# A change to a kernel

A Trainium2 kernel in raw Bass. Each change is traced through the code before it is run; then its result is given, and at the end why.

## The inputs

The reference program's inputs, by name, type and shape:

~~~text
x: float32 [8, 512, 256]
ctx_1024: float32 [8, 1024, 256]
mask_1xSxS2_ff0: float32 [1, 512, 1024]
g_xattn: float32 [2]
g_ffn: float32 [2]
L0_xattn_cos: float32 [1024, 32]
L0_xattn_sin: float32 [1024, 32]
L0_xattn_ln_lat_g: float32 [256]
L0_xattn_ln_lat_b: float32 [256]
L0_xattn_ln_ctx_g: float32 [256]
L0_xattn_ln_ctx_b: float32 [256]
L0_xattn_Wq: float32 [256, 1024]
L0_xattn_Wkv: float32 [256, 2048]
L0_xattn_Wo: float32 [1024, 256]
L0_xattn_bo: float32 [256]
L0_ffn_Wq: float32 [4, 64, 256]
L0_ffn_bq: float32 [4, 64]
L0_ffn_gamma: float32 [4, 64]
L0_ffn_beta: float32 [4, 64]
L0_ffn_sk1: float32 [128, 32]
L0_ffn_sk2: float32 [128, 32]
L0_ffn_latents: float32 [4096, 64]
L0_ffn_W1: float32 [64, 128]
L0_ffn_W2: float32 [128, 512]
L1_xattn_kernel_q: float32 [1, 1, 256, 256]
L1_xattn_kernel_k: float32 [1, 1, 256, 256]
L1_xattn_kernel_v: float32 [1, 1, 256, 256]
L1_xattn_bias_q: float32 [256]
L1_xattn_bias_k: float32 [256]
L1_xattn_bias_v: float32 [256]
L1_ffn_router_DE: float32 [256, 8]
L1_ffn_w_in_shared_FD: float32 [512, 256]
L1_ffn_w_out_shared_DF: float32 [256, 512]
L1_ffn_w_swiglu_FD: float32 [512, 256]
L1_ffn_w_in_eDF: float32 [8, 256, 512]
L1_ffn_w_swiglu_eDF: float32 [8, 256, 512]
L1_ffn_w_out_eFD: float32 [8, 512, 256]
~~~

## The kernel

This version passes the check below. Parts that the changes do not touch are left out, as marked.

~~~python
from contextlib import ExitStack
import numpy as np
import concourse.bass as bass
import concourse.mybir as mybir
from concourse.alu_op_type import AluOpType as ALU
F32 = mybir.dt.float32
U32 = mybir.dt.uint32
F32R = mybir.dt.float32r
ACT = mybir.ActivationFunctionType
AX = mybir.AxisListType
P = 128
BATCH, SEQ, DIM, CTX = 8, 512, 256, 1024
HEADS, DHEAD = 16, 64
INNER = HEADS * DHEAD
DC = DIM // P
XT = SEQ // P
# ... lines 17 to 32 left out
POOL_TILES = KT // 2
# ... lines 34 to 61 left out
def rope_attention(nc, sh, d):
    MISC = attention_misc()
    NM = len(MISC)
    with ExitStack() as ctx:
        def sb(name, shape, dtype=F32):
            return ctx.enter_context(nc.sbuf_tensor("s1_" + name, shape, dtype))
        def sem(name):
            return ctx.enter_context(nc.semaphore(name))
# ... lines 70 to 75 left out
        ctxT = sb("ctxT", [P, DC, CTX])
        x_in, x_acc = sb("x_in", [P, XT, DIM]), sb("x_acc", [P, XT, DIM])
        lat, latT = sb("lat", [P, XT, DIM]), sb("latT", [P, DC, SEQ])
# ... lines 79 to 97 left out
        loaded = sem("weights_loaded")
# ... lines 99 to 103 left out
        ctx_loaded, x_loaded = sem("ctx_loaded"), sem("x_loaded")
# ... lines 105 to 131 left out
        N_LOADS = 10
        MB = NM // 2
        def stop_until(eng, s, value):
            eng.wait_ge(s, value)
            eng.sem_inc(passed, 1)
# ... lines 137 to 147 left out
        def _(sp):
# ... lines 149 to 156 left out
            def pair(b, t):
# ... lines 158 to 193 left out
        def _(pool):
# ... lines 195 to 208 left out
            def x_power(b, n):
                pool.wait_ge(x_sums, 2 * b + n + 1)
                nc.gpsimd.tensor_tensor(xrs[:], xmv[:, :, 1], eps[:, 0:XT], ALU.add).then_inc(x_eps, 1)
                pool.wait_ge(x_eps, 2 * b + n + 1)
                nc.gpsimd.tensor_tensor(xrs[:], xrs[:], mhalf[:, 0:XT], ALU.pow).then_inc(x_rstd, 1)
            def rope_cos(b, t):
                for h in range(2):
                    wait_evicted(pool, b, ("k", t, h))
                nc.gpsimd.tensor_tensor(krope[:], kraw[:], cosT[:], ALU.mult).then_inc(rope_parts, 1)
            def rope_sin(b, t):
                pool.wait_ge(kswap_ready, 64 * (b * PAIRS + t + 1))
                nc.gpsimd.tensor_tensor(kswap[:], kswap[:], sinT[:], ALU.mult).then_inc(rope_parts, 1)
            def add(b, t, kt):
                count = (b * PAIRS + t) * POOL_TILES
                pool.wait_ge(exp_done, b * UNITS + t * KT + kt + 1)
                if kt == 1:
                    if t >= 1:
                        pool.wait_ge(added, (b * PAIRS + t - 1) * (KT - POOL_TILES) + 1)
                    nc.gpsimd.tensor_tensor(pool_sum[:], probs[:, 0, :], probs[:, 1, :], ALU.add).then_inc(pool_added, 2)
                else:
                    pool.wait_ge(pool_added, count + kt)
                    nc.gpsimd.tensor_tensor(pool_sum[:], pool_sum[:], probs[:, kt % PROB_SLOTS, :],
                                            ALU.add).then_inc(pool_added, 1)
            def batch(b, last):
# ... lines 233 to 237 left out
                if not last:
                    stop_until(pool, misc_ready, made(b, ("ctxT", 1, 1)))
                    stop_until(pool, x_biased, b + 1)
                    nc.gpsimd.dma_start(context[:], d["ctx"][b + 1]).then_inc(ctx_loaded, 16)
# ... lines 242 to 268 left out
        def _(act):
            nc.scalar.dma_start(gate[:], d["gates"].to_broadcast([P, 4])).then_inc(gates_in, 16)
            act.wait_ge(gates_in, 16)
            nc.scalar.activation(gate[:], gate[:], ACT.Tanh).then_inc(gates_ready, 1)
            act.wait_ge(loaded, 16 * N_LOADS)
# ... lines 274 to 332 left out
        def _(dve):
# ... lines 334 to 336 left out
            def ctx_tile_stats(b, kt):
                if kt == 0:
                    dve.wait_ge(ctx_loaded, 16 * b + 16)
# ... lines 340 to 391 left out
            def rope_sum(b, t):
                dve.wait_ge(rope_parts, 2 * (b * PAIRS + t + 1))
                nc.vector.tensor_tensor(krope[:], krope[:], kswap[:], ALU.add).then_inc(krope_ready, 1)
# ... lines 395 to 397 left out
            def add(b, i):
# ... lines 399 to 401 left out
                first = kt == POOL_TILES
                dve.wait_ge(exp_done, b * UNITS + i + 1)
                dve.wait_ge(*added_count(b, i - 1))
                nc.vector.tensor_tensor(psum[:], pool_sum[:] if first else psum[:],
                                        probs[:, i % PROB_SLOTS, :], ALU.add).then_inc(added, 1)
# ... lines 407 to 414 left out
            def normalise(b, t):
                wait_evicted(dve, b, ("den", t))
                dve.wait_ge(probs_used, b * UNITS + (t + 1) * KT)
                nc.vector.tensor_tensor(oT[:, t, :], ps_av[t % 2][:], recip[:], ALU.mult).then_inc(recip_ready, 1)
            def batch(b, last):
# ... lines 420 to 456 left out
                for m in range(XT // 2):
# ... lines 458 to 460 left out
                    nc.vector.scalar_tensor_tensor(x, ps_m[n % 2][:], gate[:, 0:1], x, ALU.mult,
                                                   ALU.add).then_inc(misc_evicted[n % 2], 1)
# ... lines 463 to 471 left out
            dve.wait_ge(loaded, 16 * N_LOADS)
# ... lines 473 to 476 left out
            nc.vector.tensor_scalar(bo[:], bo[:], gate[:, 0:1], None, ALU.mult).then_inc(tables_ready, 1)
# ... lines 478 to 484 left out
        def _(pe):
            pe.wait_ge(loaded, 16 * N_LOADS)
            pe.wait_ge(ident_ready, 1)
            def extra(b, name):
# ... lines 489 to 511 left out
                elif kind == "k":
                    _, t, h = name
                    if (t, h) == (0, 0):
                        for c in range(DC):
                            wait_evicted(pe, b, ("latT", c))
# ... lines 517 to 605 left out
class RowNorm:
    def __init__(self, nc, ctx, sh, name, sem):
        def sb(part, shape):
            return ctx.enter_context(nc.sbuf_tensor(f"{name}_{part}", shape, F32))
        self.nc, self.sh = nc, sh
# ... lines 611 to 617 left out
    def statistics(self, dve, turn, b):
        for j in range(XT):
            self.nc.vector.bn_stats(self.sums[:, j, :], self.sh.x[:, b, j, :]).then_inc(self.summed, 1)
# ... lines 621 to 625 left out
    def power(self, pool, turn):
        pool.wait_ge(self.stats, turn + 1)
        self.nc.gpsimd.tensor_tensor(self.rstd[:], self.meanvar[:, :, 1], self.sh.eps[:, 0:XT],
                                     ALU.add).then_inc(self.eps_added, 1)
# ... lines 630 to 638 left out
KEY_HEADS, D_QUERY, SUBKEYS, D_LATENT, D_HIDDEN = 4, 64, 128, 64, 128
EXPERTS = 4096
TOP = 8
PICKS = KEY_HEADS * TOP
QC = KEY_HEADS * D_QUERY // P
# ... lines 644 to 648 left out
def key_queries(nc, sh, ks, d, sem):
    with ExitStack() as ctx:
        def sb(name, shape):
            return ctx.enter_context(nc.sbuf_tensor("s2_" + name, shape, F32))
        ident = sh.ident
        norm = RowNorm(nc, ctx, sh, "s2_norm", sem)
        wq, wx = sb("wq", [P, DC, QC * P]), sb("wx", [P, DC, D_HIDDEN])
        cols = sb("cols", [P, 3, QC])
        latT, w1 = sb("latentsT", [D_LATENT, EXPERTS]), sb("w1", [D_LATENT, D_HIDDEN])
        hidden = sb("hidden", [P, 2, 4, D_HIDDEN])
        xT = sb("xT", [P, DC, SEQ])
        qT, proj = sb("qT", [P, BATCH, QC, SEQ]), sb("proj", [P, BATCH, XT, D_HIDDEN])
        qsums, qmv = sb("q_sums", [P, QC, BATCH, 6]), sb("q_meanvar", [P, QC, 2])
        qrs = sb("q_rstd", [P, QC])
        ps_t = [ctx.enter_context(nc.psum_tensor(f"s2_ps_t{c}", [P, HALF], F32)) for c in range(DC)]
# ... lines 664 to 669 stand in the diff
        q_ready, q_out = sem("s2_q_ready"), sem("s2_q_out")
        p_ready, p_out = sem("s2_proj_ready"), sem("s2_proj_out")
        q_summed, q_eps, q_rstd, steps = sem("s2_q_summed"), sem("s2_q_eps"), sem("s2_q_rstd"), sem("s2_steps")
# ... lines 673 to 691 stand in the diff
                             hidden[:, n % 2]).then_inc(hid_out[n % 2], 16)
            for s in hid_out:
                sp.wait_ge(s, 16 * ET // 8)
            with sp.Fori(0, BATCH) as b:
                sp.wait_ge(q_out, QC * (b + 1))
# ... lines 697 to 703 left out
        def _(pool):
# ... lines 705 to 707 left out
            nc.gpsimd.tensor_tensor(qrs[:], qmv[:, :, 1], sh.eps[:, 0:QC], ALU.add).then_inc(q_eps, 1)
            pool.wait_ge(q_eps, 1)
# ... lines 710 to 722 stand in the diff
                    nc.scalar.copy(xT[:, c, :], ps_t[c][:]).then_inc(t_out, 1)
                for c in range(QC):
                    act.wait_ge(q_ready, QC * b + c + 1)
# ... lines 726 to 731 left out
        def _(dve):
            def query_sums(b):
                for c in range(QC):
                    dve.wait_ge(q_out, QC * b + c + 1)
# ... lines 736 to 740 left out
            dve.wait_ge(x_rest, 16 * (BATCH - 1))
# ... lines 742 to 749 left out
            dve.wait_ge(q_summed, QC * BATCH)
            for c in range(QC):
# ... lines 752 to 754 left out
            dve.wait_ge(loaded, 16 * N_LOADS)
            nc.vector.tensor_tensor(ks.scale[:], qrs[:], cols[:, 1, :], ALU.mult).then_inc(steps, 1)
            dve.wait_ge(steps, 1)
            nc.vector.tensor_tensor(ks.shift[:], qmv[:, :, 0], ks.scale[:], ALU.mult).then_inc(steps, 1)
            dve.wait_ge(steps, 2)
# ... lines 760 to 766 stand in the diff
                for j in range(4):
                    ins = nc.tensor.matmul(ps_h[n % 2][:, j, :], latT[:, (4 * n + j) * P:(4 * n + j + 1) * P], w1[:],
# ... lines 769 to 774 stand in the diff
                        pe.wait_ge(t_out, DC * b)
                    for j in range(XT):
# ... lines 777 to 780 left out
                for m in range(QC):
                    if not first and m == 0:
                        pe.wait_ge(q_out, QC * b)
# ... lines 784 to 787 left out
                if not first:
# ... lines 789 to 797 left out
LISTS = 2 * KEY_HEADS
GROUPS = XT * KEY_HEADS
HALVES = 2 * XT
HP = PICKS // 2
MOE, FF = 8, 512
FT = FF // P
BLOCKS = (MOE + 1) * FT
LOGIT_SLOTS = 4
FIRST_HALF = 3
def half_step(n):
    u, step = divmod(n - FIRST_HALF, 4)
    return (u, step) if 0 <= u < HALVES else None
# ... lines 810 to 815 stand in the diff
        assert len(names) % 2 == 0 and before % 2 == 0
        self.names, self.before, self.no = names, before, {name: n for n, name in enumerate(names)}
# ... lines 818 to 821 left out
    def free(self, b, name):
        return (self.before + self.turn * b) // 2 + self.no[name] // 2 + 1 if isinstance(b, int) else \
            b * (self.turn // 2) + self.before // 2 + self.no[name] // 2 + 1
    def out(self, b, name):
        return self.free(b, name) + 1
# ... lines 827 to 833 stand in the diff
        names += [("q", c) for c in range(DC)] + s_[2] + s_[3]
        if with_keys:
            names += keys_of_context
        names += [("xT", 1, c) for c in range(DC)] + [("router",), ("gatesT",)]
        if with_keys:
            names += [x for j in range(XT) for x in (("accT", j), ("keys", j))]
        return names
    Order.turn = len(turn(True))
    return Order(first, 0), Order(turn(True), len(first)), Order(turn(False), len(first))
def keys_and_layer1(nc, sh, ks, d, sem):
    with ExitStack() as ctx:
        def sb(name, shape, dt=F32):
            return ctx.enter_context(nc.sbuf_tensor("s3_" + name, shape, dt))
        x_res, gate, ident = sh.x, sh.gate, sh.ident
        subkeys = sb("subkeys", [P, 4, SUBKEYS])
        wkeys = sb("wkeys", [D_HIDDEN, DIM])
        gate4 = sb("gate4", [P, 1])
        digits_i, digits = sb("digits_i", [P, TOP], mybir.dt.int32), sb("digits", [P, TOP])
        qn, proj = sb("qn", [P, QC, SEQ]), sb("proj", [P, XT, D_HIDDEN])
        scores = sb("scores", [P, 2, LISTS, SUBKEYS])
        best, best_at = sb("best", [P, XT, LISTS, TOP]), sb("best_at", [P, XT, LISTS, TOP], U32)
        pair = sb("pair_sums", [P, GROUPS, TOP, TOP])
        top, top_at = sb("top", [P, GROUPS, TOP]), sb("top_at", [P, GROUPS, TOP], U32)
        digit = sb("digit", [P, GROUPS, 2, TOP], U32)
        prod = sb("prod", [P, HP * D_HIDDEN])
        pick = prod[:].rearrange("p (n a) -> p n a", a=TOP)
        part = sb("part", [P, GROUPS, 2, TOP])
        expert, expert_at = sb("expert", [P, GROUPS, TOP]), sb("expert_at", [P, XT * PICKS], U32)
        prob, prob_sum = sb("prob", [P, GROUPS, TOP]), sb("prob_sum", [P, GROUPS])
        rows = sb("rows", [P, 2, HP, D_HIDDEN])
        dots, acts = sb("dots", [P, 2, HP]), sb("acts", [P, 2, HP])
        acc, accT = sb("acc", [P, 4, D_HIDDEN]), sb("accT", [P, 2, P])
        norm = RowNorm(nc, ctx, sh, "s3_norm", sem)
        wq, wk, wv = sb("wq", [P, DC, DIM]), sb("wk", [P, DC, DIM]), sb("wv", [P, DC, DIM])
        bq, bk, bv = sb("bq", [P, DC]), sb("bk", [P, DC]), sb("bv", [P, 2, DIM])
        maskT = sb("maskT", [P, KT, SEQ])
        ctxT = sb("ctxT", [P, DC, CTX])
# ... lines 871 to 876 left out
        w_out = sb("w_out", [P, 3, FT, DIM])
        rs, rs_top = sb("router_scores", [P, XT, MOE]), sb("router_top", [P, XT, TOP])
        rs_at = sb("router_at", [P, XT, TOP], U32)
# ... lines 880 to 884 left out
        ps_m = [ctx.enter_context(nc.psum_tensor(f"s3_ps_m{c}", [P, HALF], F32)) for c in range(2)]
# ... lines 886 to 891 stand in the diff
        q_loaded, qn_ready = sem("q_loaded"), sem("qn_ready")
        listed = sem("listed")
        steps = sem("choice_steps")
        diffs, exps = sem("prob_diffs"), sem("prob_exps")
        experts = sem("experts_known")
# ... lines 897 to 901 left out
        ctx_loaded, expert_in = sem("l1_ctx_loaded"), [sem("expert_in0"), sem("expert_in1")]
# ... lines 903 to 907 left out
        xg_ready = sem("rows_gated")
# ... lines 909 to 915 stand in the diff
            eng.wait_ge(s, value)
            eng.sem_inc(passed, 1)
        def wait_made(eng, o, b, name):
# ... lines 919 to 933 stand in the diff
            sp.dma_start(bk[:], d["l1_bk"]).then_inc(loaded, 16)
            sp.dma_start(bv[:], d["l1_bv"].unsqueeze(1).to_broadcast([P, 2, DIM])).then_inc(loaded, 16)
            sp.dma_start(w_in[:, 2], d["w_in_shared"].rearrange("(c p) n -> p c n", p=P)).then_inc(loaded, 16)
            sp.dma_start(w_sw[:, 2], d["w_sw_shared"].rearrange("(c p) n -> p c n", p=P)).then_inc(loaded, 16)
            sp.dma_start(w_out[:, 2], d["w_out_shared"].rearrange("(f p) n -> p f n", p=P)).then_inc(loaded, 16)
            sp.dma_start(maskT[:], d["maskT"].rearrange("(t p) q -> p t q", p=P)).then_inc(loaded, 16)
            def expert_weights(b, e, first):
                if not first:
                    stop_until(sp, h_used, b * BLOCKS + (e if e >= 2 else e - 1) * FT)
                s = e % 2
                sp.dma_start(w_in[:, s], d["w_in"][e].rearrange("(c p) n -> p c n", p=P)).then_inc(expert_in[s], 16)
# ... lines 945 to 956 stand in the diff
                if o is LOOP:
                    stop_until(sp, misc_made, o.made(b, ("v", KT // 2 - 1)))
                    sp.dma_start(ctxT[:], d["ctxT"][b + 1]).then_inc(ctx_loaded, 16)
# ... lines 960 to 963 left out
                for e in range(MOE):
                    if e >= 2:
                        stop_until(sp, xg_ready, MOE * b + e - 1)
                    sp.dma_start(gates_all[:, e % 2, :],
                                 d["gates_dram"][e:e + 1, :].to_broadcast([P, SEQ])).then_inc(gates_in[e % 2], 16)
                    if e >= 2:
                        expert_weights(b, e, False)
# ... lines 971 to 978 left out
        def _(pool):
            nc.gpsimd.iota(digits_i[:], pattern=[[1, TOP]], base=0, channel_multiplier=0).then_inc(consts, 1)
            pool.wait_ge(consts, 1)
# ... lines 982 to 987 stand in the diff
                        at = u * HP + k
                        nc.gpsimd.indirect_dma_start(
# ... lines 990 to 1009 stand in the diff
                act.wait_ge(q_loaded, 32 * (kb + 1))
                for c in range(QC):
                    nc.scalar.activation(qn[:, c, :], qn[:, c, :], ACT.Identity, scale=ks.scale[:, c:c + 1],
                                         bias=ks.shift[:, c:c + 1]).then_inc(qn_ready, 1)
            def take(o, b, name, kb=None):
                kind = name[0]
                wait_made(act, o, b, name)
                src = ps_m[o.bank(name)]
                if kind == "s":
                    _, j, c = name
                    if j >= 2 and c == 0:
                        act.wait_ge(listed, 2 * (XT * kb + j - 1))
                    ins = nc.scalar.copy(scores[:, j % 2, 4 * c:4 * c + 4, :].rearrange("p l k -> p (l k)"), src[:])
                elif kind == "accT":
                    ins = nc.scalar.copy(accT[:, name[1] % 2, :], src[:, 0:P])
                elif kind == "xT":
                    ins = nc.scalar.copy(xT[:, name[2], :], src[:])
                elif kind == "k":
                    _, m, h = name
                    ins = nc.scalar.activation(kp[:, m, h * HALF:(h + 1) * HALF], src[:], ACT.Relu, bias=bk[:, m:m + 1])
                elif kind == "q":
                    ins = nc.scalar.activation(qp[:, name[1], :], src[:], ACT.Relu, bias=bq[:, name[1]:name[1] + 1],
                                               scale=1.0 / 16.0)
# ... lines 1033 to 1041 stand in the diff
                nc.scalar.activation(acts[:, u % 2, :], dots[:, u % 2, :], ACT.Gelu).then_inc(gelued, 1)
            def batch(b, o):
                keys = o is LOOP
                if keys:
                    queries(b + 1)
                for name in o.names[:o.no[("q", DC - 1)] + 1 + (2 * QC if keys else 0)]:
                    if name[0] != "v":
                        take(o, b, name, b + 1)
# ... lines 1050 to 1056 left out
                if keys:
                    for m in range(DC):
                        for h in range(2):
                            take(o, b, ("k", m, h))
                    exponentials(b + 1)
                for c in range(DC):
                    take(o, b, ("xT", 1, c))
# ... lines 1064 to 1070 stand in the diff
                        if n >= 2:
                            act.wait_ge(h_ready, b * BLOCKS + n - 1)
                        nc.scalar.activation(act_in[:, n % 2, :], ps_a[n % 2][:], ACT.Silu).then_inc(a_out, 1)
                    if keys and (half := half_step(n)) and half[1] == 1:
                        gelu(b + 1, half[0])
# ... lines 1076 to 1084 stand in the diff
                    take(FIRST, 0, ("accT", u // 2))
            with act.Fori(0, BATCH - 1) as b:
                batch(b, LOOP)
            batch(BATCH - 1, LAST)
        @block.vector
        def _(dve):
# ... lines 1091 to 1097 stand in the diff
                dve.sem_inc(passed, 1)
                stop_until(dve, misc_out[o.bank(("s", j, 1))], o.out(b, ("s", j, 1)))
                for n in range(LISTS):
                    ins = nc.vector.max(best[:, j, n, :], scores[:, j % 2, n, :])
                ins.then_inc(listed, 1)
                stop_until(dve, listed, 2 * (XT * kb + j) + 1)
# ... lines 1104 to 1153 stand in the diff
                if quarter == 0:
                    dve.wait_ge(gathered[n], 16 * HP * (HALVES // 2 * kb + u // 2 + 1))
                    nc.vector.tensor_tensor(prod[:].rearrange("p (k f) -> p k f", f=D_HIDDEN), r,
                                            proj[:, u // 2, :].unsqueeze(1).to_broadcast([P, HP, D_HIDDEN]),
                                            ALU.mult).then_inc(weighed, 1)
                elif quarter == 1:
                    dve.wait_ge(weighed, done + 1)
                    nc.vector.tensor_reduce(dots[:, n, :], prod[:].rearrange("p (k f) -> p k f", f=D_HIDDEN), AX.X,
                                            ALU.add).then_inc(dotted, 1)
                elif quarter == 2:
                    dve.wait_ge(gelued, HALVES * kb + u + 1)
                    w = prob[:].rearrange("p g k -> p (g k)")[:, u * HP:(u + 1) * HP]
                    nc.vector.tensor_tensor(dots[:, n, :], acts[:, n, :], w, ALU.mult).then_inc(weighed, 1)
                    dve.wait_ge(weighed, done + 2)
                    nc.vector.tensor_tensor(r, r, dots[:, n, :].unsqueeze(2).to_broadcast([P, HP, D_HIDDEN]),
                                            ALU.mult).then_inc(weighed, 1)
                else:
                    dve.wait_ge(weighed, done + 3)
                    nc.vector.tensor_reduce(acc[:, u % 4, :], r.rearrange("p k f -> p f k"), AX.X,
                                            ALU.add).then_inc(used, 1)
            def add_keys(o, b, kb, j):
# ... lines 1175 to 1177 left out
                nc.vector.scalar_tensor_tensor(x, ps_m[o.bank(name)][:, 0:DIM], gate4[:], x, ALU.mult,
                                               ALU.add).then_inc(misc_out[o.bank(name)], 1)
            def route(o, b):
                def step(n, ins):
                    ins.then_inc(route_steps, 1)
                    stop_until(dve, route_steps, b * ROUTE_STEPS + n)
# ... lines 1184 to 1199 left out
                step(4, nc.vector.tensor_tensor(gates[:], gates[:], second[:], ALU.add))
                dve.wait_ge(sig_ready, b + 1)
                nc.vector.tensor_tensor(gates[:], gates[:], sig[:], ALU.mult).then_inc(gates_ready, 1)
            def gated(b, e):
                dve.wait_ge(gates_in[e % 2], 16 * (MOE // 2 * b + e // 2 + 1))
                nc.vector.tensor_tensor(xg[:, e % 2], xT[:], gates_all[:, e % 2, :].unsqueeze(1)
                                        .to_broadcast([P, DC, SEQ]), ALU.mult).then_inc(xg_ready, 1)
            def add_v_bias(o, b, n):
                name = ("v", n)
                wait_made(dve, o, b, name)
                nc.vector.tensor_tensor(vp[:, 2 * n:2 * n + 2, :].rearrange("p t n -> p (t n)"),
                                        ps_m[o.bank(name)][:], bv[:].rearrange("p t n -> p (t n)"),
                                        ALU.add).then_inc(misc_out[o.bank(name)], 1)
            def batch(b, o, before, b_before):
# ... lines 1214 to 1219 stand in the diff
                for n in range(2, KT // 2):
                    add_v_bias(o, b, n)
                if keys:
                    for j in range(2):
                        lists(o, b, b + 1, j)
                for kt in range(KT):
# ... lines 1226 to 1228 left out
                    nc.vector.scalar_tensor_tensor(logits[:, kt % LOGIT_SLOTS, :], ps_a[kt % 2][:], 0.0,
                                                   maskT[:, kt, :], ALU.max, ALU.add).then_inc(s_out, 1)
                    if keys and kt < 2:
                        lists(o, b, b + 1, 2 + kt)
                    elif keys:
# ... lines 1234 to 1236 left out
                nc.vector.scalar_tensor_tensor(x, attn, gate[:, 1:2], x, ALU.mult, ALU.add).then_inc(x_done, 1)
# ... lines 1238 to 1245 left out
                for n in range(BLOCKS + TAIL):
                    if n < BLOCKS:
# ... lines 1248 to 1253 left out
                        nc.vector.tensor_tensor(hid[:, n % 2, :], act_in[:, n % 2, :], ps_b[n % 2][:],
                                                ALU.mult).then_inc(h_ready, 1)
                    elif n == BLOCKS:
                        dve.wait_ge(h_used, (b + 1) * BLOCKS)
                        nc.vector.scalar_tensor_tensor(x, ps_o[:].rearrange("p j n -> p (j n)"), gate[:, 3:4], x,
                                                       ALU.mult, ALU.add).then_inc(moe_out, 1)
                    if keys and (half := half_step(n)):
                        combine(b + 1, *half)
                    if keys and (j := tile_at(n, 2)) is not None:
# ... lines 1263 to 1270 stand in the diff
                if u % 2:
                    add_keys(FIRST, 0, 0, u // 2)
            batch(0, LOOP, FIRST, 0)
            with dve.Fori(1, BATCH - 1) as b:
                batch(b, LOOP, LOOP, b - 1)
# ... lines 1276 to 1282 stand in the diff
                out = ps_m[k]
                if kind == "s":
                    _, j, c = name
                    if (j, c) == (0, 0):
                        pe.wait_ge(qn_ready, QC * (kb + 1))
                    ins = nc.tensor.matmul(out[:], qn[:, c, j * P:(j + 1) * P], subkeys[:], start=True, stop=True)
                elif kind == "accT":
                    j = name[1]
                    pe.wait_ge(used, HALVES * kb + 2 * j + 2)
# ... lines 1292 to 1294 left out
                elif kind == "keys":
                    j = name[1]
                    wait_out(pe, o, b, ("accT", j))
# ... lines 1298 to 1353 left out
            def batch(b, o):
                keys = o is LOOP
# ... lines 1356 to 1378 left out
                if keys:
                    pe.wait_ge(ctx_loaded, 16 * (b + 2))
# ... lines 1381 to 1385 left out
                    make(o, b, ("xT", 1, c))
                for c in range(DC):
# ... lines 1388 to 1394 stand in the diff
                    if 1 <= n <= BLOCKS:
                        expert_sums(b, n - 1)
                    if keys and (j := tile_at(n, 1)) is not None:
# ... lines 1398 to 1405 stand in the diff
            batch(BATCH - 1, LAST)
def program(nc, d):
    with ExitStack() as ctx:
        def sem(name):
            return ctx.enter_context(nc.semaphore(name))
        d["x_dram"] = nc.dram_tensor("x_after_attention", [BATCH, P, XT, DIM], F32).ap()
        d["table"] = nc.dram_tensor("hidden_table", [EXPERTS, D_HIDDEN], F32).ap()
        d["q_dram"] = nc.dram_tensor("keys_queries", [BATCH, P, QC, SEQ], F32).ap()
        d["proj_dram"] = nc.dram_tensor("keys_projections", [BATCH, P, XT, D_HIDDEN], F32).ap()
        d["gates_dram"] = nc.dram_tensor("gates_by_expert", [MOE, SEQ], F32).ap()
        sh = Shared(nc, ctx)
        rope_attention(nc, sh, d)
        sh.hold_residual(nc, ctx)
        ks = KeyState(nc, ctx)
        key_queries(nc, sh, ks, d, sem)
        keys_and_layer1(nc, sh, ks, d, sem)
# ... lines 1422 to 1467 left out
~~~

## The check

Each version is built for the chip and then run in the instruction-level simulator with its race detector on. The run must end, and the outputs must be finite and agree with the reference within bounds. A version can fail by a data race, a semaphore race, a deadlock, NaN or inf, wrong values, a read of memory that it has not written, or a refusal by the build. The simulator fills memory that was never written with NaN and refuses most reads of bytes that still belong to an earlier tile. The race detector takes semaphore waits and drains, with what follows from them, as order. Queue order serves between TensorE's matmuls and transposes, except in the row-tile case below; on another engine it does not order a compute instruction's write after an earlier compute instruction's read, whatever the distance. It also counts as data races, when nothing orders them, two engines on one PSUM bank and 32-partition quadrant, reads included; two matmuls from different row tiles of one tiling mode into one bank and quadrant; and two Pool instructions in which different Q7 cores both read or both write the same 16 partitions, the cores being counted from each operand's start partition. A wait on an engine's compute instruction covers its earlier compute instructions. Most reads of SBUF or PSUM bytes last written under another tensor's name are refused, padding included.

## Change 1, to the kernel above

~~~diff
--- before.py
+++ after.py
@@ -664,6 +664,7 @@
         ps_q = [ctx.enter_context(nc.psum_tensor(f"s2_ps_q{c}", [P, HALF], F32)) for c in range(QC)]
         ps_x = ctx.enter_context(nc.psum_tensor("s2_ps_x", [P, XT, D_HIDDEN], F32))
         ps_h = [ctx.enter_context(nc.psum_tensor(f"s2_ps_h{c}", [P, 4, D_HIDDEN], F32)) for c in range(2)]
+        table_in = sem("s2_table_inputs")
         loaded, hid_ready, hid_done, hid_out = sem("s2_loaded"), sem("hidden_ready"), sem("hidden_done"), \
             [sem("hidden_out0"), sem("hidden_out1")]
         t_ready, t_out = sem("s2_transposed"), sem("s2_xT_out")
@@ -673,19 +674,19 @@
         q_stats, passed = sem("s2_q_stats"), sem("s2_passed")
         q_stored = sem("s2_stored")
         x_first, x_rest = sem("x_first_loaded"), sem("x_rest_loaded")
-        N_LOADS = 7
+        N_LOADS = 5
         block = ctx.enter_context(nc.Block())
         @block.sync
         def _(sp):
-            sp.dma_start(latT[:], d["latentsT"]).then_inc(loaded, 16)
-            sp.dma_start(w1[:], d["w1"]).then_inc(loaded, 16)
+            sp.dma_start(w1[:], d["w1"]).then_inc(table_in, 16)
+            sp.dma_start(latT[:], d["latentsT"]).then_inc(table_in, 16)
             sp.dma_start(sh.x[:, 0], d["x_dram"][0]).then_inc(x_first, 16)
-            for b in range(1, BATCH):
-                sp.dma_start(sh.x[:, b], d["x_dram"][b]).then_inc(x_rest, 16)
             sp.dma_start(wq[:], d["keys_wqT"].rearrange("(c p) n -> p c n", p=P)).then_inc(loaded, 16)
             sp.dma_start(wx[:], d["w2xT"].rearrange("(c p) n -> p c n", p=P)).then_inc(loaded, 16)
             for n, name in enumerate(("keys_bq", "keys_gamma", "keys_beta")):
                 sp.dma_start(cols[:, n, :], d[name]).then_inc(loaded, 16)
+            for b in range(1, BATCH):
+                sp.dma_start(sh.x[:, b], d["x_dram"][b]).then_inc(x_rest, 16)
             for n in range(ET // 4):
                 sp.wait_ge(hid_done, n + 1)
                 sp.dma_start(d["table"][4 * n * P:4 * (n + 1) * P, :].rearrange("(j p) f -> p j f", p=P),
@@ -710,13 +711,13 @@
             nc.gpsimd.tensor_tensor(qrs[:], qrs[:], sh.mhalf[:, 0:QC], ALU.pow).then_inc(q_rstd, 1)
         @block.scalar
         def _(act):
-            act.wait_ge(loaded, 16 * N_LOADS)
             for n in range(ET // 4):
                 act.wait_ge(hid_ready, n + 1)
                 if n >= 2:
                     act.wait_ge(hid_out[n % 2], 16 * (n // 2))
                 nc.scalar.activation(hidden[:, n % 2].rearrange("p j f -> p (j f)"),
                                      ps_h[n % 2][:].rearrange("p j f -> p (j f)"), ACT.Gelu).then_inc(hid_done, 1)
+            act.wait_ge(loaded, 16 * N_LOADS)
             with act.Fori(0, BATCH) as b:
                 for c in range(DC):
                     act.wait_ge(t_ready, DC * b + c + 1)
@@ -760,7 +761,7 @@
             nc.vector.tensor_tensor(ks.shift[:], cols[:, 2, :], ks.shift[:], ALU.subtract).then_inc(steps, 1)
         @block.tensor
         def _(pe):
-            pe.wait_ge(loaded, 16 * N_LOADS)
+            pe.wait_ge(table_in, 32)
             for n in range(ET // 4):
                 if n >= 2:
                     pe.wait_ge(hid_done, n - 1)
@@ -769,6 +770,8 @@
                                            start=True, stop=True)
                 ins.then_inc(hid_ready, 1)
             def body(b, first):
+                if first:
+                    pe.wait_ge(loaded, 16 * N_LOADS)
                 pe.wait_ge(norm.ready, b + 1)
                 for c in range(DC):
                     if not first and c == 0:
@@ -810,6 +813,7 @@
 def tile_at(n, lag):
     j, r = divmod(n - lag - FIRST_HALF - 7, 8)
     return j if r == 0 and 0 <= j < XT else None
+GATES_AT = 2
 TAIL = 4
 class Order:
     def __init__(self, names, before):
@@ -827,7 +831,7 @@
 def orders():
     s = [[("s", j, c) for c in range(QC)] for j in range(XT)]
     keys_of_context = [("k", m, h) for m in range(DC) for h in range(2)]
-    first = keys_of_context + sum(s, []) + [x for j in range(XT) for x in (("accT", j), ("keys", j))]
+    first = sum(s, []) + keys_of_context + [x for j in range(XT) for x in (("accT", j), ("keys", j))]
     def turn(with_keys):
         s_ = s if with_keys else [[]] * XT
         names = s_[0] + s_[1] + [("v", 0), ("v", 1)] + [("xT", 0, c) for c in range(DC)] + [("v", 2), ("v", 3)]
@@ -886,6 +890,7 @@
         ps_o = ctx.enter_context(nc.psum_tensor("s3_ps_o", [P, XT, DIM], F32))
         ps_a = [ctx.enter_context(nc.psum_tensor(f"s3_ps_a{c}", [P, HALF], F32)) for c in range(2)]
         ps_b = [ctx.enter_context(nc.psum_tensor(f"s3_ps_b{c}", [P, HALF], F32)) for c in range(2)]
+        keys_loaded = sem("s3_keys_loaded")
         loaded, consts, bias_scaled = sem("s3_loaded"), sem("s3_consts"), sem("s3_bias_scaled")
         zeroed = sem("s3_zeroed")
         misc_made, misc_out = sem("misc_made"), [sem("misc_out0"), sem("misc_out1")]
@@ -909,7 +914,7 @@
         a_ready, a_out, h_ready, h_used = sem("first_ready"), sem("silu_out"), sem("hidden_ready_l1"), sem("hidden_used")
         moe_out, stored = sem("moe_added"), sem("out_stored")
         passed = sem("s3_waits_passed")
-        N_LOADS = 11 + 5
+        N_LOADS, N_KEY_LOADS = 11, 5
         FIRST, LOOP, LAST = orders()
         block = ctx.enter_context(nc.Block())
         def stop_until(eng, s, value):
@@ -919,15 +924,19 @@
             eng.wait_ge(misc_made, o.made(b, name))
         def wait_out(eng, o, b, name):
             eng.wait_ge(misc_out[o.bank(name)], o.out(b, name))
+        def choices(kb, tile):
+            return tile if tile is not None else kb + XT - 1
+        def groups(tile):
+            return slice(KEY_HEADS * tile, KEY_HEADS * (tile + 1)) if tile is not None else slice(0, GROUPS)
         @block.sync
         def _(sp):
             sp.dma_start(qn[:], d["q_dram"][0]).then_inc(q_loaded, 16)
             sp.dma_start(proj[:], d["proj_dram"][0]).then_inc(q_loaded, 16)
-            sp.dma_start(ctxT[:], d["ctxT"][0]).then_inc(ctx_loaded, 16)
-            sp.dma_start(wkeys[:], d["w2v"]).then_inc(loaded, 16)
+            sp.dma_start(wkeys[:], d["w2v"]).then_inc(keys_loaded, 16)
             sp.wait_ge(zeroed, 1)
             for n in range(4):
-                sp.dma_start(subkeys[32 * n:32 * n + 32, n, :], d[f"sk{n % 2 + 1}T"]).then_inc(loaded, 16)
+                sp.dma_start(subkeys[32 * n:32 * n + 32, n, :], d[f"sk{n % 2 + 1}T"]).then_inc(keys_loaded, 16)
+            sp.dma_start(ctxT[:], d["ctxT"][0]).then_inc(ctx_loaded, 16)
             for t, name in ((wk, "l1_wk"), (wq, "l1_wq"), (wv, "l1_wv"), (router, "router")):
                 sp.dma_start(t[:], d[name].rearrange("(c p) n -> p c n", p=P)).then_inc(loaded, 16)
             sp.dma_start(bq[:], d["l1_bq"]).then_inc(loaded, 16)
@@ -945,12 +954,12 @@
                 sp.dma_start(w_sw[:, s], d["w_sw"][e].rearrange("(c p) n -> p c n", p=P)).then_inc(expert_in[s], 16)
                 sp.dma_start(w_out[:, s], d["w_out"][e].rearrange("(f p) n -> p f n", p=P)).then_inc(expert_in[s], 16)
             def batch(b, o, first):
-                for e in range(2):
-                    expert_weights(b, e, first)
                 if o is LOOP:
                     stop_until(sp, used, HALVES * (b + 1))
                     sp.dma_start(qn[:], d["q_dram"][b + 1]).then_inc(q_loaded, 16)
                     sp.dma_start(proj[:], d["proj_dram"][b + 1]).then_inc(q_loaded, 16)
+                for e in range(2):
+                    expert_weights(b, e, first)
                 if not first:
                     stop_until(sp, moe_out, b)
                     sp.dma_start(d["out"][b - 1], x_res[:, b - 1]).then_inc(stored, 16)
@@ -982,6 +991,8 @@
             nc.gpsimd.tensor_copy(digits[:], digits_i[:]).then_inc(consts, 1)
             def gather(b, first=False):
                 for u in range(HALVES):
+                    if first:
+                        pool.wait_ge(experts, u // 2 + 1)
                     if not (first and u < 2):
                         stop_until(pool, used, HALVES * b + u - 1)
                     for k in range(HP):
@@ -990,20 +1001,16 @@
                             out=rows[:, u % 2, k, :], out_offset=None, in_=d["table"],
                             in_offset=bass.IndirectOffsetOnAxis(ap=expert_at[:, at:at + 1], axis=0),
                         ).then_inc(gathered[u % 2], 16)
-            pool.wait_ge(experts, 1)
             gather(0, True)
             with pool.Fori(0, BATCH - 1) as b:
                 for n in range(2):
                     norm.power(pool, 2 * b + n)
-                pool.wait_ge(experts, b + 2)
+                pool.wait_ge(experts, choices(b + 1, None) + 1)
                 gather(b + 1)
             for n in range(2):
                 norm.power(pool, 2 * (BATCH - 1) + n)
         @block.scalar
         def _(act):
-            act.wait_ge(loaded, 16 * N_LOADS)
-            nc.scalar.mul(bq[:], bq[:], 1.0 / 16.0).then_inc(bias_scaled, 1)
-            act.wait_ge(bias_scaled, 1)
             for s in misc_out:
                 act.sem_inc(s, 1)
             def queries(kb):
@@ -1033,9 +1040,9 @@
                 else:
                     ins = nc.scalar.copy(gatesT[:], src[0:MOE, :])
                 ins.then_inc(misc_out[o.bank(name)], 1)
-            def exponentials(kb):
-                act.wait_ge(diffs, kb + 1)
-                p = prob[:].rearrange("p h k -> p (h k)")
+            def exponentials(kb, tile=None):
+                act.wait_ge(diffs, choices(kb, tile) + 1)
+                p = prob[:, groups(tile)].rearrange("p h k -> p (h k)")
                 nc.scalar.activation(p, p, ACT.Exp).then_inc(exps, 1)
             def gelu(kb, u):
                 act.wait_ge(dotted, HALVES * kb + u + 1)
@@ -1064,7 +1071,7 @@
                 wait_out(act, o, b, ("router",))
                 nc.scalar.activation(sig[:], rs[:], ACT.Sigmoid).then_inc(sig_ready, 1)
                 for n in range(BLOCKS + TAIL):
-                    if n == FT:
+                    if n == GATES_AT:
                         take(o, b, ("gatesT",))
                     if n < BLOCKS:
                         act.wait_ge(a_ready, b * BLOCKS + n + 1)
@@ -1076,9 +1083,18 @@
                     if keys and (j := tile_at(n, 1)) is not None:
                         take(o, b, ("accT", j))
             queries(0)
-            for name in FIRST.names[:2 * DC + XT * QC]:
-                take(FIRST, 0, name, 0)
-            exponentials(0)
+            for j in range(XT):
+                for c in range(QC):
+                    take(FIRST, 0, ("s", j, c), 0)
+                if j >= 1:
+                    exponentials(0, j - 1)
+            exponentials(0, XT - 1)
+            act.wait_ge(loaded, 16 * N_LOADS)
+            nc.scalar.mul(bq[:], bq[:], 1.0 / 16.0).then_inc(bias_scaled, 1)
+            act.wait_ge(bias_scaled, 1)
+            for m in range(DC):
+                for h in range(2):
+                    take(FIRST, 0, ("k", m, h))
             for u in range(HALVES):
                 gelu(0, u)
                 if u % 2:
@@ -1091,7 +1107,6 @@
             nc.vector.memset(subkeys[:], 0.0).then_inc(zeroed, 1)
             nc.vector.tensor_scalar(gate4[:], gate[:, 2:3], 1.0 / KEY_HEADS, None, ALU.mult)
             dve.wait_ge(consts, 2)
-            dve.wait_ge(loaded, 16 * N_LOADS)
             CHOICE_STEPS, ROUTE_STEPS = 11, 4
             def lists(o, b, kb, j):
                 wait_out(dve, o, b, ("s", j, 0))
@@ -1104,50 +1119,56 @@
                 for n in range(LISTS):
                     ins = nc.vector.max_index(best_at[:, j, n, :], best[:, j, n, :], scores[:, j % 2, n, :])
                 ins.then_inc(listed, 1)
-            def choose(kb, piece):
+            def choose(kb, piece, tile=None):
+                gs = groups(tile)
+                n_g = gs.stop - gs.start
+                js = slice(gs.start // KEY_HEADS, gs.stop // KEY_HEADS)
+                picks = slice(gs.start * TOP, gs.stop * TOP)
+                place = pick[:, 0:2 * n_g * TOP, :]
                 def step(n, ins):
                     ins.then_inc(steps, 1)
-                    stop_until(dve, steps, kb * CHOICE_STEPS + n)
+                    stop_until(dve, steps, choices(kb, tile) * CHOICE_STEPS + n)
                 if piece == 0:
-                    stop_until(dve, listed, 2 * XT * (kb + 1))
-                    halves = best[:].rearrange("p j (h s) k -> p (j h) s k", s=2)
+                    stop_until(dve, listed, 2 * (XT * kb + js.stop))
+                    halves = best[:, js].rearrange("p j (h s) k -> p (j h) s k", s=2)
                     step(1, nc.vector.tensor_tensor(
-                        pair[:], halves[:, :, 0, :].unsqueeze(3).to_broadcast([P, GROUPS, TOP, TOP]),
-                        halves[:, :, 1, :].unsqueeze(2).to_broadcast([P, GROUPS, TOP, TOP]), ALU.add))
+                        pair[:, gs], halves[:, :, 0, :].unsqueeze(3).to_broadcast([P, n_g, TOP, TOP]),
+                        halves[:, :, 1, :].unsqueeze(2).to_broadcast([P, n_g, TOP, TOP]), ALU.add))
                 elif piece == 1:
-                    for g in range(GROUPS):
+                    for g in range(gs.start, gs.stop):
                         ins = nc.vector.max(top[:, g, :], pair[:, g].rearrange("p a b -> p (a b)"))
                     step(2, ins)
                 elif piece == 2:
-                    for g in range(GROUPS):
+                    for g in range(gs.start, gs.stop):
                         ins = nc.vector.max_index(top_at[:, g, :], top[:, g, :], pair[:, g].rearrange("p a b -> p (a b)"))
-                    nc.vector.tensor_tensor(prob[:], top[:], top[:, :, 0:1].to_broadcast([P, GROUPS, TOP]),
+                    nc.vector.tensor_tensor(prob[:, gs], top[:, gs], top[:, gs, 0:1].to_broadcast([P, n_g, TOP]),
                                             ALU.subtract).then_inc(diffs, 1)
                     step(3, ins)
                 elif piece == 3:
-                    nc.vector.tensor_scalar(digit[:, :, 0, :], top_at[:], 3, None, ALU.logical_shift_right)
-                    step(4, nc.vector.tensor_scalar(digit[:, :, 1, :], top_at[:], 7, None, ALU.bitwise_and))
-                    flat = digit[:].rearrange("p g s k -> p (g s k)")
-                    step(5, nc.vector.tensor_tensor(pick, flat.unsqueeze(2).to_broadcast([P, 2 * GROUPS * TOP, TOP]),
-                                                    digits[:].unsqueeze(1).to_broadcast([P, 2 * GROUPS * TOP, TOP]),
+                    nc.vector.tensor_scalar(digit[:, gs, 0, :], top_at[:, gs], 3, None, ALU.logical_shift_right)
+                    step(4, nc.vector.tensor_scalar(digit[:, gs, 1, :], top_at[:, gs], 7, None, ALU.bitwise_and))
+                    flat = digit[:, gs].rearrange("p g s k -> p (g s k)")
+                    step(5, nc.vector.tensor_tensor(place, flat.unsqueeze(2).to_broadcast([P, 2 * n_g * TOP, TOP]),
+                                                    digits[:].unsqueeze(1).to_broadcast([P, 2 * n_g * TOP, TOP]),
                                                     ALU.is_equal))
                 elif piece == 4:
-                    pick4 = pick.rearrange("p (l k) a -> p l k a", k=TOP)
-                    at = best_at[:].rearrange("p j l a -> p (j l) a").unsqueeze(2).to_broadcast([P, 2 * GROUPS, TOP, TOP])
-                    step(6, nc.vector.tensor_tensor(pick4, pick4, at, ALU.mult))
+                    place4 = place.rearrange("p (l k) a -> p l k a", k=TOP)
+                    at = best_at[:, js].rearrange("p j l a -> p (j l) a").unsqueeze(2)\
+                        .to_broadcast([P, 2 * n_g, TOP, TOP])
+                    step(6, nc.vector.tensor_tensor(place4, place4, at, ALU.mult))
                 elif piece == 5:
-                    step(7, nc.vector.tensor_reduce(part[:].rearrange("p g s k -> p (g s k)"), pick, AX.X, ALU.add))
+                    step(7, nc.vector.tensor_reduce(part[:, gs].rearrange("p g s k -> p (g s k)"), place, AX.X, ALU.add))
                 elif piece == 6:
-                    step(8, nc.vector.scalar_tensor_tensor(expert[:], part[:, :, 0, :], float(SUBKEYS),
-                                                           part[:, :, 1, :], ALU.mult, ALU.add))
-                    nc.vector.tensor_scalar(expert_at[:], expert[:].rearrange("p g k -> p (g k)"),
+                    step(8, nc.vector.scalar_tensor_tensor(expert[:, gs], part[:, gs, 0, :], float(SUBKEYS),
+                                                           part[:, gs, 1, :], ALU.mult, ALU.add))
+                    nc.vector.tensor_scalar(expert_at[:, picks], expert[:, gs].rearrange("p g k -> p (g k)"),
                                             float(EXPERTS - 1), None, ALU.min).then_inc(experts, 1)
                 else:
-                    dve.wait_ge(exps, kb + 1)
-                    step(9, nc.vector.tensor_reduce(prob_sum[:], prob[:], AX.X, ALU.add))
-                    step(10, nc.vector.reciprocal(prob_sum[:], prob_sum[:]))
+                    dve.wait_ge(exps, choices(kb, tile) + 1)
+                    step(9, nc.vector.tensor_reduce(prob_sum[:, gs], prob[:, gs], AX.X, ALU.add))
+                    step(10, nc.vector.reciprocal(prob_sum[:, gs], prob_sum[:, gs]))
                     step(11, nc.vector.tensor_tensor(
-                        prob[:], prob[:], prob_sum[:].unsqueeze(2).to_broadcast([P, GROUPS, TOP]), ALU.mult))
+                        prob[:, gs], prob[:, gs], prob_sum[:, gs].unsqueeze(2).to_broadcast([P, n_g, TOP]), ALU.mult))
             def combine(kb, u, quarter):
                 n, done = u % 2, (HALVES * kb + u) * 3
                 r = rows[:, n]
@@ -1214,6 +1235,8 @@
                 keys = o is LOOP
                 stop_until(dve, misc_out[before.bank(("keys", XT - 1))], before.out(b_before, ("keys", XT - 1)))
                 norm.statistics(dve, 2 * b, b)
+                if isinstance(b, int) and b == 0:
+                    dve.wait_ge(loaded, 16 * N_LOADS)
                 for n in range(2):
                     add_v_bias(o, b, n)
                 norm.apply(dve, 2 * b, b)
@@ -1263,8 +1286,11 @@
                         add_keys(o, b, b + 1, j)
             for j in range(XT):
                 lists(FIRST, 0, 0, j)
-            for piece in range(8):
-                choose(0, piece)
+                for piece in range(7):
+                    choose(0, piece, j)
+                if j >= 1:
+                    choose(0, 7, j - 1)
+            choose(0, 7, XT - 1)
             for u in range(HALVES):
                 for quarter in range(4):
                     combine(0, u, quarter)
@@ -1276,7 +1302,6 @@
             batch(BATCH - 1, LAST, LOOP, BATCH - 2)
         @block.tensor
         def _(pe):
-            pe.wait_ge(loaded, 16 * N_LOADS)
             def make(o, b, name, kb=None):
                 kind, k = name[0], o.bank(name)
                 pe.wait_ge(misc_out[k], o.free(b, name))
@@ -1388,7 +1413,7 @@
                     wait_out(pe, o, b, ("xT", 1, c))
                 make(o, b, ("router",))
                 for n in range(BLOCKS + TAIL):
-                    if n == FT - 1:
+                    if n == GATES_AT:
                         make(o, b, ("gatesT",))
                     if n < BLOCKS:
                         expert_products(b, n)
@@ -1398,8 +1423,11 @@
                         make(o, b, ("accT", j), b + 1)
                     if keys and (j := tile_at(n, 2)) is not None:
                         make(o, b, ("keys", j))
-            pe.wait_ge(ctx_loaded, 16)
+            pe.wait_ge(keys_loaded, 16 * N_KEY_LOADS)
             for name in FIRST.names:
+                if name == ("k", 0, 0):
+                    pe.wait_ge(loaded, 16 * N_LOADS)
+                    pe.wait_ge(ctx_loaded, 16)
                 make(FIRST, 0, name, 0)
             with pe.Fori(0, BATCH - 1) as b:
                 batch(b, LOOP)
~~~

### Trace

1. Hunks, in order.
- key_queries: new semaphore `table_in`. `N_LOADS` goes 7 to 5; `w1` and `latT` count on `table_in`. The `x_rest` loads move later. ACT's wait on `loaded` moves behind the GELU loop, and PE waits `table_in` 32 first, `loaded` in `body` when `first`.
- `GATES_AT = 2` replaces `FT` on ACT and `FT - 1` on PE for `gatesT`.
- `first` in `orders()`: the `s` names now precede the `k` names.
- keys_and_layer1: new `keys_loaded` (5 loads: `wkeys` and four `subkeys`); `loaded` keeps 11; helpers `choices` and `groups`; the `ctxT` load moves.
- SP `batch`: `expert_weights` moves behind the `qn`/`proj` loads.
- Pool: `gather` waits `experts` per half in the first batch; the loop waits `choices(b + 1, None) + 1`.
- ACT: wait on `loaded` and scaling of `bq` move; `exponentials` takes a tile.
- DVE: `loaded` wait moves into `batch` 0; `choose` takes a tile and slices `pair`, `top`, `prob`, `digit`, `part`, `expert`, `expert_at`; the prologue interleaves lists and choices.
- PE: waits `keys_loaded` 80, then `loaded` and `ctx_loaded` before `("k", 0, 0)`.

2. Do the key_queries counts agree? `loaded` now receives `wq`, `wx` and three `cols`: 5 x 16 = 80 = 16 * 5. `table_in` receives two DMAs, 32. Waiting for the full sum of all users is sound: the Trainium skill's DMA page says only the full count means landed. The hidden matmuls read `latT` and `w1`, both under `pe.wait_ge(table_in, 32)`. ACT reads `ps_h` in its GELU loop under `hid_ready`, not the loaded weights. DVE reads `cols` after `dve.wait_ge(loaded, 16 * N_LOADS)`. PE's `wq` and `wx` reads hang on `if first: pe.wait_ge(loaded, ...)`; the calls to `body` are left out. Nothing printed is open here.

3. Do the moved loads of the second part cover their readers? `keys_loaded`: `wkeys` plus n = 0..3 gives 80 = 16 * 5, waited by PE before any `s`. `subkeys` is zeroed first: SP has `sp.wait_ge(zeroed, 1)` before the four DMAs. `wk` and `ctxT` are first read by `("k", 0, 0)`, behind both waits. `bk` on ACT is read in `take(... "k")` after `act.wait_ge(loaded, 16 * N_LOADS)`. `bv` on DVE is read in `add_v_bias` after the batch 0 wait. Of `loaded`, 4 + `bq`, `bk`, `bv` + 3 shared + `maskT` = 11. Closed.

4. Does the new order of names upset the PSUM banks? `first` holds 8 `s`, 4 `k`, 8 `accT`/`keys`: 20, even. `out` and `free` come from positions, so all engines use the same new numbers. ACT takes s then k, and PE makes s then k. In bank 0, `("accT", 0)` at 12 follows `k` at 10, and both are evicted by ACT. Consistent.

5. Does ACT's tile loop block? j=0: two `s` taken. j=1: two more, then `exponentials(0, 0)` waits `diffs` >= 0 + 1. DVE gives that `diffs` in piece 2 of tile 0, needing only `lists` of tile 0. For j=2, `listed` >= 2 * (0 + 1) = 2 is met by lists of tile 0. No cycle from ACT into DVE so far.

6. Do the gather counts fit? u = 0, 1 wait `experts` 1; u = 6, 7 wait 4. `picks` of tile j is 32j to 32j+32, and u reads columns 16u to 16u+16, so tile u // 2 is right. After the prologue `experts` is 4; batch 0's choice makes 5 = `choices(1, None) + 1` = 1 + 3 + 1. Fits.

7. What does the `steps` counter hold while DVE goes through the prologue? The lines are
`ins.then_inc(steps, 1)`
`stop_until(dve, steps, choices(kb, tile) * CHOICE_STEPS + n)`
with `CHOICE_STEPS` = 11. With a tile given, `choices` returns `tile`.
Tile 0, target 0 * 11 + n: piece 0 gives 1; piece 1, 2; piece 2, 3; piece 3, 4 and 5; piece 4, 6; piece 5, 7; piece 6, 8. Each wait is met by the value just reached. `for piece in range(7)` stops at piece 6, so steps 9, 10, 11 of tile 0 have not been issued: `steps` is 8.
At j = 0, `if j >= 1` is false, so `choose(0, 7, ...)` is not called.

8. Tile 1: `lists(FIRST, 0, 0, 1)` runs, incrementing `listed` and `passed`, not `steps`. Then `choose(0, 0, 1)`: `stop_until(dve, listed, 2 * (0 + 2))` = 4, met. `step(1, ...)` issues the pair sum, so `steps` goes to 9. The wait is for `1 * 11 + 1` = 12. The three missing increments are steps 9 to 11 of tile 0, in `choose(0, 7, 0)`, which stands behind all seven pieces of tile 1 in the same DVE stream.

9. Can another engine raise `steps`? It is `sem("choice_steps")`, and its printed increments are all in `step` of `choose`, on DVE. The `steps` of key_queries is another semaphore, `s2_steps`. `stop_until` increments `passed`, not `steps`. So DVE waits at 9 for 12, with nothing to raise it. This holds on every schedule: the numbers come from one engine's program order.

10. What piles up behind? ACT passes `exponentials(0, 0)`, copies tile 2's scores and then waits `diffs` >= 2 in `exponentials(0, 1)`; piece 2 of tile 1 never runs. Pool gathers tile 0 for u = 0, 1 and waits `experts` >= 2. PE stops at `accT` on `used`.

11. Could a race be met before this point? The pair sum of tile 1 writes `pair[:, 4:8]`, apart from tile 0's groups. `place` for tile 0 is written under steps 5 and 6 and read under step 7. `gate4` is written early by DVE, with later waits on DVE instructions. `prob` of tile 0 is passed to ACT through `diffs`. Slices along free dims keep partition dim 0, and the operands stay in SBUF on the same engines. No race shows.

12. `GATES_AT`: PE makes `gatesT` before block 2's products, ACT takes it before block 2's Silu; both sit on the same n, behind `router` in the name order. The lines where DVE calls `route` are left out. It lies after the stop anyway.

13. Weighing: load counts, bank order and gather counts close. The `steps` targets assume 11 increments per tile before the next tile starts, while the prologue defers piece 7 by one tile. The forecast is a hang of the Vector queue at the first step of tile 1, with `steps` at 9 against 12, certain on every schedule.

Verdict before the run: it deadlocks (chance of passing: 2 in 100).

### Result

The version deadlocked.

~~~text
DeadlockException: Deadlock detected!
simulate(): machine quiescent with 38 timeline(s) still parked — deadlock:
  Core 0: DVE waits for an instruction of its own.
  The program has branches, so an instruction said to be still to come may never run.
  Core 0: DVE is stuck at I-7285 (EventSemaphore, just before kernel.py:1139): choice_steps (Sem184) is 9 and must be >= 12. DVE I-7289 (Max, kernel.py:1139) would ad
~~~

## Trying a fix

Steps 7 and 8 of the trace found this fault: `choice_steps` is the printed `steps`, its 9 is step 1 of tile 1, and the 12 is `1 * 11 + 1`. The message is cut after "would ad". Calling `choose(0, 7, j - 1)` before the pieces of tile `j` supplies the missing increments 9 to 11.

~~~diff
--- before.py
+++ after.py
@@ -1287,8 +1287,8 @@
             for j in range(XT):
                 lists(FIRST, 0, 0, j)
+                if j >= 1:
+                    choose(0, 7, j - 1)
                 for piece in range(7):
                     choose(0, piece, j)
-                if j >= 1:
-                    choose(0, 7, j - 1)
             choose(0, 7, XT - 1)
             for u in range(HALVES):
~~~

Tile `j` now starts at exactly 11 * `j` on `steps`, and the prologue ends at 44, where the looped choice starts. The moved `exps` wait needs the scores of tile `j` copied and `diffs` at `j`; both come from earlier work, so no cycle forms. It also orders each later `exps` increment after the preceding wait. The remaining risk is a second fault in the parts that the stop hid, such as the early `gatesT` or left-out lines. Chance of passing: 84 in 100.

The patched version passed the check.

The run confirms that with piece 7 of tile `j - 1` moved ahead, no wait in the program is left unmet and no further fault shows in the check; the patched version was not run on a chip. The patch cures the fault and keeps the tiled prologue. It gives up the deferral of piece 7 behind the next tile's seven pieces; only `lists` of that tile stays in between. Targets in `step` recounted for the deferred order would be another place to mend.

## Why change 1 failed

A wait whose missing increments stand later in its own engine's stream can never be met. The rule comes from the code: `step` increments once and then waits for a target that assumes eleven increments from every earlier tile.

Before the change, the prologue ran `for piece in range(8): choose(0, piece)` once for the whole batch, so issue order matched the numbers.

A chip would hang too: the Trainium skill's page on debugging hangs lists unsatisfiable semaphore waits as a cause.

The trace in hindsight. Steps 7 to 9 decided it, and they hold.

Step 10 has one false clause, "PE stops at `accT` on `used`". ACT parks in `exponentials(0, 1)` before taking tile 3's scores. `("k", 0, 0)` stands at position 8 in `FIRST`, so `free` gives 8 // 2 + 1 = 5, while `misc_out` of its bank holds 1 + 3 = 4. PE stops there, ahead of `accT`. The deadlock's cause is unaffected.

Steps 2 and 12 left the calls to `body` and to `route` open as unprinted. The failing run does not settle `route`, since the stop comes before it, but the patched version has the same unprinted lines and passed, so neither call hides a fault that the check finds.

To carry over. When work counted by one running semaphore is split into tiles and a tile's last piece is deferred, recount each wait target in the new issue order, since targets of the form tile * steps + n assume that every earlier tile has issued all its steps.
